# Moving the off-order steps of the transpose-bank rotation, deriving the tail's PSUM banks from the rotation tables, and folding the transpose-ahead helper back into the TensorE period

A Trainium2 kernel in raw Bass, reviewed for correctness before it was run.

## The reference

~~~python
import numpy as np
import jax
import jax.numpy as jnp
def _softmax(x, axis=-1):
    return jax.nn.softmax(x, axis=axis)
def _gelu(x):
    return jax.nn.gelu(x, approximate=True)
def _silu(x):
    return jax.nn.silu(x)
def _sigmoid(x):
    return jax.nn.sigmoid(x)
def _layernorm(x, axis=-1, eps=1e-05):
    m = jnp.mean(x, axis=axis, keepdims=True)
    v = jnp.var(x, axis=axis, keepdims=True)
    return (x - m) / jnp.sqrt(v + eps)
def _scatter_add(tgt, idx, src, axis=0):
    return tgt.at[idx].add(src)
def _segment_sum(src, seg, n):
    return jax.ops.segment_sum(src, seg, n)
kernel_name = 'mk_rec_standalone_d1_rec_r8_2bf238'
def setup_inputs(seed: int=0):
    np.random.seed(seed)
    _w = jnp.asarray
    def _rec_inputs():
        import jax
        import jax.numpy as jnp
        _rk = jax.random.key(seed)
        r_behavior_emb = -0.000161372 + 0.999968 * jax.random.normal(jax.random.fold_in(_rk, 1), (512, 200, 128), jnp.float32)
        r_candidate_emb = 0.00222621 + 0.99962 * jax.random.normal(jax.random.fold_in(_rk, 2), (512, 128), jnp.float32)
        return (r_behavior_emb, r_candidate_emb)
    r_behavior_emb, r_candidate_emb = _rec_inputs()
    def _L0_rec_setup():
        import jax, jax.numpy as jnp
        import numpy as np
        B, S, E = (512, 200, 128)
        ATT_H, MLP_H = (128, 256)
        def _glorot(key, shape):
            fan_in, fan_out = (shape[0], shape[1])
            lim = np.sqrt(6.0 / (fan_in + fan_out)).astype(np.float32)
            return jax.random.uniform(key, shape, jnp.float32, -lim, lim)
        key = jax.random.key(seed)
        ks = jax.random.split(key, 10)
        return {'behavior_emb': jax.random.normal(ks[0], (B, S, E), jnp.float32), 'candidate_emb': jax.random.normal(ks[1], (B, E), jnp.float32), 'fc1_w': _glorot(ks[2], (2 * E, ATT_H)), 'fc1_b': jnp.zeros((ATT_H,), jnp.float32), 'fc2_w': _glorot(ks[3], (ATT_H, 1)), 'fc2_b': jnp.zeros((1,), jnp.float32), 'mlp1_w': _glorot(ks[4], (2 * E, MLP_H)), 'mlp1_b': jnp.zeros((MLP_H,), jnp.float32), 'mlp2_w': _glorot(ks[5], (MLP_H, 1)), 'mlp2_b': jnp.zeros((1,), jnp.float32)}
    _L0_rec_all = _L0_rec_setup()
    _L0_rec_in = {k: v for k, v in _L0_rec_all.items() if k in ('fc1_w', 'fc1_b', 'fc2_w', 'fc2_b', 'mlp1_w', 'mlp1_b', 'mlp2_w', 'mlp2_b')}
    del _L0_rec_all
    return {'r_behavior_emb': r_behavior_emb, 'r_candidate_emb': r_candidate_emb, 'L0_rec_fc1_w': _L0_rec_in['fc1_w'], 'L0_rec_fc1_b': _L0_rec_in['fc1_b'], 'L0_rec_fc2_w': _L0_rec_in['fc2_w'], 'L0_rec_fc2_b': _L0_rec_in['fc2_b'], 'L0_rec_mlp1_w': _L0_rec_in['mlp1_w'], 'L0_rec_mlp1_b': _L0_rec_in['mlp1_b'], 'L0_rec_mlp2_w': _L0_rec_in['mlp2_w'], 'L0_rec_mlp2_b': _L0_rec_in['mlp2_b']}
def reference(r_behavior_emb, r_candidate_emb, L0_rec_fc1_w, L0_rec_fc1_b, L0_rec_fc2_w, L0_rec_fc2_b, L0_rec_mlp1_w, L0_rec_mlp1_b, L0_rec_mlp2_w, L0_rec_mlp2_b):
    import jax
    import jax.numpy as jnp
    def _L0_rec_ref(behavior_emb, candidate_emb, fc1_w, fc1_b, fc2_w, fc2_b, mlp1_w, mlp1_b, mlp2_w, mlp2_b):
        import jax, jax.numpy as jnp
        import numpy as np
        B, S, E = (512, 200, 128)
        ATT_H, MLP_H = (128, 256)
        def _glorot(key, shape):
            fan_in, fan_out = (shape[0], shape[1])
            lim = np.sqrt(6.0 / (fan_in + fan_out)).astype(np.float32)
            return jax.random.uniform(key, shape, jnp.float32, -lim, lim)
        W_b, W_c = (fc1_w[:E], fc1_w[E:])
        h = jax.nn.relu(jnp.einsum('bse,eh->bsh', behavior_emb, W_b) + (candidate_emb @ W_c)[:, None, :] + fc1_b)
        scores = jnp.einsum('bsh,h->bs', h, fc2_w[:, 0]) + fc2_b[0]
        attn = jax.nn.softmax(scores, axis=-1)
        user_interest = jnp.einsum('bse,bs->be', behavior_emb, attn)
        x = jnp.concatenate([user_interest, candidate_emb], axis=1)
        z = jax.nn.relu(x @ mlp1_w + mlp1_b)
        logit = (z @ mlp2_w + mlp2_b)[:, 0]
        return logit
    y = _L0_rec_ref(r_behavior_emb, r_candidate_emb, L0_rec_fc1_w, L0_rec_fc1_b, L0_rec_fc2_w, L0_rec_fc2_b, L0_rec_mlp1_w, L0_rec_mlp1_b, L0_rec_mlp2_w, L0_rec_mlp2_b)
    return y
_drawn_inputs = setup_inputs
def setup_inputs(seed=0):
    import zlib
    import numpy as np
    out = dict(_drawn_inputs(seed))
    spreads = {'L0_rec_fc1_b': (0.0, 0.8), 'L0_rec_mlp1_b': (0.0, 0.1)}
    factors = {}
    for name, (base, spread) in spreads.items():
        noise = np.random.default_rng([zlib.crc32(name.encode()), seed]).standard_normal(out[name].shape)
        drawn = base * np.exp(spread * noise) if base else spread * noise
        out[name] = jnp.asarray(drawn.astype(out[name].dtype))
    for name, factor in factors.items():
        out[name] = (out[name] * factor).astype(out[name].dtype)
    return out
~~~

## The kernel before

This version passed the check below.

~~~python
from contextlib import ExitStack
import concourse.bass as bass
from concourse import mybir
F32 = mybir.dt.float32
F32R = mybir.dt.float32r
ALU = mybir.AluOpType
ACT = mybir.ActivationFunctionType
AX = mybir.AxisListType
P = 128
PARTS = 8
GROUPS = [4, 4, 4, 4, 3, 3, 3]
NG = len(GROUPS)
STARTS = [sum(GROUPS[:k]) for k in range(NG)]
X_BUFS = 4
SCALAR_TILES = [5, 2, 2, 1, 1, 1, 0]
BY_SCALAR = sum(SCALAR_TILES)
BY_POOL = 21 - BY_SCALAR
SUMMED = 4
SPLIT_BUFS = 4
Z_BANKS = 3
Z_SHORT = (1, 27)
T_SHORT = (19, 21)
T_BANKS = 3
Q = 32
PIECES = 3
WARM_UP = 7
AHEAD = 3
LOW_AHEAD = 2
TAIL = 4
def rotation(n, short):
    count = X_BUFS * NG
    slots = list(range(n))
    for g in range(n, 2 * count):
        by_age = sorted(range(n), key=lambda b: max(i for i, used in enumerate(slots) if used == b))
        slots.append(by_age[1 if g % count in short else 0])
    assert slots[:count] == slots[count:]
    used = [next(d for d in range(1, count) if slots[count + g - d] == slots[g]) for g in range(count)]
    return slots[:count], used
ROTATION = {"split": rotation(SPLIT_BUFS, ()), "z": rotation(Z_BANKS, Z_SHORT), "xt": rotation(T_BANKS, T_SHORT)}
def slot(q, k, buffers):
    return ROTATION[buffers][0][q * NG + k]
def back(q, k, buffers):
    return ROTATION[buffers][1][q * NG + k]
FIRST_COLS = {"ident": P, "row_mask": 3 * P // PARTS, "fold": Q, "row_first": P // PARTS, "same_row": P,
              "w_b": P, "w_c": P, "b1": 1, "f2": 1, "b2": 1}
LATER_COLS = {"w_mlp": 4 * P, "b_mlp": 2, "w_out": 2, "b_out": 1}
def attention_pooling_kernel(nc, behavior, candidate, first, later, out):
    B, S, E = behavior.shape
    H = P
    assert E == P and S % PARTS == 0
    TILES = S // PARTS
    ROWS = P // PARTS
    CHUNKS = B // ROWS
    NB = B // P
    assert sum(GROUPS) == TILES and CHUNKS % X_BUFS == 0 and X_BUFS == 4
    RUN = (TILES + 1) // 2
    RUN_START = [0, TILES - RUN]
    FIRST_RUN_GROUPS = next(k for k in range(NG) if STARTS[k] >= RUN)
    PART_CHUNKS = [(0, CHUNKS - TAIL), (CHUNKS - TAIL, CHUNKS)]
    CAND_PARTS = [(0, 1), (1, NB)]
    DIRECT = BY_SCALAR + BY_POOL
    assert TILES - DIRECT == SUMMED == P // Q and STARTS[5] < DIRECT < STARTS[6]
    behavior_v = behavior.rearrange("(c r) (a t) e -> c (r a) (t e)", r=ROWS, a=PARTS)
    with ExitStack() as ctx:
        def sb(name, shape, dt=F32):
            return ctx.enter_context(nc.sbuf_tensor(name, shape, dt))
        def sem(name):
            return ctx.enter_context(nc.semaphore(name))
        x = [sb(f"x{i}", [P, TILES * E]) for i in range(X_BUFS)]
        xh = [sb(f"xh{i}", [P, 4 * P], F32R) for i in range(SPLIT_BUFS)]
        xl = [sb(f"xl{i}", [P, 4 * P], F32R) for i in range(SPLIT_BUFS)]
        hidden = [sb(f"hidden{i}", [P, TILES, P]) for i in range(2)]
        scores = [sb(f"scores{i}", [P, RUN * Q]) for i in range(2)]
        part_max = sb("part_max", [P, Q])
        part_max_t = sb("part_max_t", [P, Q])
        row_max_t = sb("row_max_t", [P, Q // PARTS])
        row_max_wide = sb("row_max_wide", [P, Q])
        row_max = sb("row_max", [P, Q])
        exp_bias = [sb(f"exp_bias{i}", [P, 1]) for i in range(2)]
        weights = [sb(f"weights{i}", [P, TILES]) for i in range(2)]
        weights_by_row = [sb(f"weights_by_row{i}", [P, TILES, 2 * ROWS]) for i in range(2)]
        weighted = [sb(f"weighted{i}", [P, DIRECT * E]) for i in range(2)]
        weight_sums = sb("weight_sums", [P, CHUNKS, 2])
        pooled4 = sb("pooled4", [P, P])
        pooled_t = sb("pooled_t", [P, B])
        cand = sb("cand", [P, NB, E])
        cand_t = sb("cand_t", [P, B])
        first_sb = sb("first_sb", [P, sum(FIRST_COLS.values())])
        later_sb = sb("later_sb", [P, sum(LATER_COLS.values())])
        def part_of(tile, cols, name):
            names = list(cols)
            at = sum(cols[n] for n in names[:names.index(name)])
            return tile[:, at:at + cols[name]]
        ident, row_mask, fold, row_first, same_row, w_b, w_c, b1, f2, b2 = (
            part_of(first_sb, FIRST_COLS, n) for n in FIRST_COLS)
        w_mlp, b_mlp, w_out, b_out = (part_of(later_sb, LATER_COLS, n) for n in LATER_COLS)
        w_mlp = w_mlp.rearrange("p (n h) -> p n h", n=2)
        pair_half = [slice(0, ROWS), slice(ROWS, 2 * ROWS)]
        pair_mask = [row_mask[:, ROWS:3 * ROWS], row_mask[:, 0:2 * ROWS]]
        row_mask = row_mask[:, ROWS:2 * ROWS]
        w_hi = sb("w_hi", [P, H], F32R)
        w_lo = sb("w_lo", [P, H], F32R)
        f2_col = sb("f2_col", [P, 2 * Q])
        ones = sb("ones", [P, P])
        neg_bias = sb("neg_bias", [P, B])
        neg_f2 = sb("neg_f2", [P, 1])
        bias_f2 = sb("bias_f2", [P, B])
        shift_sel = sb("shift_sel", [P, CHUNKS, ROWS])
        shift = sb("shift", [P, CHUNKS])
        sums = sb("sums", [P, CHUNKS])
        inv_sums = sb("inv_sums", [P, CHUNKS])
        inv_sel = sb("inv_sel", [P, CHUNKS, ROWS])
        pooled_n = sb("pooled_n", [P, B])
        z_all = sb("z_all", [P, 2, B])
        logit = sb("logit", [P, 2, B // (P // Q)])
        quarter = [(b - a) * ROWS // (P // Q) for a, b in PART_CHUNKS]
        xt_ps = [ctx.enter_context(nc.psum_tensor(f"xt_ps{i}", [P, 512], F32)) for i in range(T_BANKS)]
        z_ps = [ctx.enter_context(nc.psum_tensor(f"z_ps{i}", [P, 512], F32)) for i in range(Z_BANKS)]
        s_ps = ctx.enter_context(nc.psum_tensor("s_ps", [P, 512], F32))
        u_ps = ctx.enter_context(nc.psum_tensor("u_ps", [P, 512], F32))
        mlp_ps = [[xt_ps[0], xt_ps[2]], [s_ps, u_ps]]
        logit_ps = xt_ps[1]
        inverse_ps = [z_ps[0], z_ps[1]]
        last_pair_ps = z_ps[2]
        last = (X_BUFS - 1, NG - 1)
        pass
        x_piece = [sem(f"x_piece{i}") for i in range(PIECES)]
        x_loaded = [sem(f"x_loaded{i}") for i in range(X_BUFS)]
        x_rest_loaded = [sem(f"x_rest_loaded{i}") for i in range(X_BUFS)]
        first_loaded = sem("first_loaded")
        cand_loaded = [sem(f"cand_loaded{i}") for i in range(2)]
        later_loaded = sem("later_loaded")
        ones_made = sem("ones_made")
        f2_col_made = sem("f2_col_made")
        part_max_cleared = sem("part_max_cleared")
        w_hi_made = sem("w_hi_made")
        w_lo_made = sem("w_lo_made")
        cand_t_done = sem("cand_t_done")
        cand_t_copied = sem("cand_t_copied")
        bias_done = sem("bias_done")
        setup_step = sem("setup_step")
        neg_f2_made = sem("neg_f2_made")
        bias_f2_made = sem("bias_f2_made")
        shift_done = sem("shift_done")
        shift_made = sem("shift_made")
        transposed = sem("transposed")
        xh_made = sem("xh_made")
        xl_made = sem("xl_made")
        z_done = sem("z_done")
        hidden_made = sem("hidden_made")
        scores_done = sem("scores_done")
        softmax_step = sem("softmax_step")
        weights_made = sem("weights_made")
        scalar_weighted = sem("scalar_weighted")
        rows_cleared = sem("rows_cleared")
        pool_step = sem("pool_step")
        last_masked = sem("last_masked")
        pooled4_copied = sem("pooled4_copied")
        pooled_t_done = sem("pooled_t_done")
        u_free = sem("u_free")
        pooled_done = sem("pooled_done")
        mlp_step = sem("mlp_step")
        row_sums_done = sem("row_sums_done")
        inv_done = sem("inv_done")
        z_all_done = sem("z_all_done")
        z_all_relu = sem("z_all_relu")
        logit_done = sem("logit_done")
        logit_made = sem("logit_made")
        stored = sem("stored")
        SOFTMAX_STEPS = 7
        POOL_STEPS = 7
        OFFLOADED = CHUNKS - 2
        BIAS_STEP = 3
        SUM_STEP = (0, 4)
        SHIFT_STEP = (0, 5)
        FIRST = 3
        def periods(eng, body):
            for c in range(FIRST):
                body(c, c % X_BUFS, c)
            with eng.Fori(0, (CHUNKS - FIRST - 1) // X_BUFS) as turn:
                for j in range(FIRST, FIRST + X_BUFS):
                    body(turn * X_BUFS + j, j % X_BUFS, FIRST)
            body(CHUNKS - 1, (CHUNKS - 1) % X_BUFS, CHUNKS - 1)
        def hidden_view(buf, k):
            return hidden[buf][:, STARTS[k]:STARTS[k] + GROUPS[k], :].rearrange("p t (b s) -> p t b s", s=PARTS)
        def score_runs(buf):
            return scores[buf][:, :].rearrange("p (t r) -> p r t", r=Q)[:, 0:2, :]
        block = ctx.enter_context(nc.Block())
        @block.sync
        def _(sp):
            cuts = [0, *(STARTS[k] * E for k in range(1, PIECES + 1)), DIRECT * E, TILES * E]
            arrivals = [*x_piece, x_loaded[0], x_rest_loaded[0]]
            candidate_v = candidate.rearrange("(n p) e -> p n e", p=P)
            for i, arrived in enumerate(arrivals):
                sp.dma_start(x[0][:, cuts[i]:cuts[i + 1]], behavior_v[0, :, cuts[i]:cuts[i + 1]]).then_inc(arrived, 16)
                if i in (0, 2):
                    a, b = CAND_PARTS[i // 2]
                    sp.dma_start(cand[:, a:b, :], candidate_v[:, a:b, :]).then_inc(cand_loaded[i // 2], 16)
            cut = DIRECT * E
            for c in range(1, X_BUFS):
                if c == 2:
                    sp.dma_start(later_sb[:, :], later).then_inc(later_loaded, 16)
                sp.dma_start(x[c][:, 0:cut], behavior_v[c, :, 0:cut]).then_inc(x_loaded[c], 16)
                sp.dma_start(x[c][:, cut:], behavior_v[c, :, cut:]).then_inc(x_rest_loaded[c], 16)
            with sp.Fori(0, CHUNKS // X_BUFS - 1) as turn:
                for j in range(X_BUFS):
                    c = turn * X_BUFS + (X_BUFS + j)
                    sp.wait_ge(scalar_weighted, (c + (1 - X_BUFS)) * BY_SCALAR)
                    sp.wait_ge(pool_step, (c - X_BUFS) * POOL_STEPS + 2)
                    sp.dma_start(x[j][:, 0:cut], behavior_v[c, :, 0:cut]).then_inc(x_loaded[j], 16)
                    sp.wait_ge(pooled_done, c + (2 - X_BUFS))
                    sp.dma_start(x[j][:, cut:], behavior_v[c, :, cut:]).then_inc(x_rest_loaded[j], 16)
            for part, (a, b) in enumerate(PART_CHUNKS):
                sp.wait_ge(logit_made, part + 1)
                sp.dma_start(out[a * ROWS:b * ROWS].rearrange("(g n) -> g n", g=P // Q),
                             logit[0:P:Q, part, 0:quarter[part]]).then_inc(stored, 16)
            sp.wait_ge(stored, 2 * 16)
        @block.gpsimd
        def _(pool):
            nc.gpsimd.memset(ones[:, :], 1.0).then_inc(ones_made, 1)
            for buf in range(2):
                nc.gpsimd.memset(weights_by_row[buf][:, :, :], 0.0).then_inc(rows_cleared, 1)
            pool.wait_ge(rows_cleared, 2)
            pool.wait_ge(first_loaded, 16)
            def mask_weights(c, buf, a):
                n = TILES - a
                pool.wait_ge(weights_made, c * 2 + 2)
                if not (isinstance(c, int) and c == 0):
                    pool.wait_ge(pooled_done, c)
                nc.gpsimd.tensor_tensor(
                    weights_by_row[buf][:, a:TILES, pair_half[buf]],
                    weights[buf][:, a:TILES].unsqueeze(2).to_broadcast([P, n, ROWS]),
                    row_mask.unsqueeze(1).to_broadcast([P, n, ROWS]), ALU.mult).then_inc(pool_step, 1)
            def weight_rows(c, q):
                done = c * POOL_STEPS
                tiles = weighted[q % 2]
                mask_weights(c, q % 2, DIRECT)
                nc.gpsimd.tensor_tensor(
                    tiles[:, BY_SCALAR * E:DIRECT * E].rearrange("p (t e) -> p t e", e=E),
                    x[q][:, BY_SCALAR * E:DIRECT * E].rearrange("p (t e) -> p t e", e=E),
                    weights[q % 2][:, BY_SCALAR:DIRECT].unsqueeze(2).to_broadcast([P, BY_POOL, E]),
                    ALU.mult).then_inc(pool_step, 1)
                def add(to, of, n):
                    nc.gpsimd.tensor_tensor(tiles[:, to * E:(to + n) * E], tiles[:, to * E:(to + n) * E],
                                            tiles[:, of * E:(of + n) * E], ALU.add).then_inc(pool_step, 1)
                pool.wait_ge(pool_step, done + 2)
                add(BY_SCALAR, BY_SCALAR + 4, 4)
                pool.wait_ge(pool_step, done + 3)
                add(BY_SCALAR, BY_SCALAR + 8, 1)
                pool.wait_ge(scalar_weighted, c * BY_SCALAR + 8)
                add(0, 4, 4)
                pool.wait_ge(pool_step, done + 5)
                add(0, BY_SCALAR, 4)
                pool.wait_ge(scalar_weighted, c * BY_SCALAR + BY_SCALAR)
                pool.wait_ge(pool_step, done + 6)
                add(0, 8, 4)
            for c in range(2):
                weight_rows(c, c)
            with pool.Fori(0, (OFFLOADED - 2) // X_BUFS) as turn:
                for j in range(2, 2 + X_BUFS):
                    weight_rows(turn * X_BUFS + j, j % X_BUFS)
            mask_weights(OFFLOADED, OFFLOADED % 2, 0)
        @block.scalar
        def _(act):
            act.dma_start(first_sb[:, :], first).then_inc(first_loaded, 16)
            act.wait_ge(setup_step, 1)
            nc.scalar.copy(part_max[:, :], f2_col[:, 0:Q]).then_inc(part_max_cleared, 1)
            act.wait_ge(first_loaded, 16)
            nc.scalar.copy(w_hi[:, :], w_b).then_inc(w_hi_made, 1)
            nc.scalar.mul(neg_f2[:, :], f2, -1.0).then_inc(neg_f2_made, 1)
            def copy_candidates(part):
                a, b = CAND_PARTS[part]
                act.wait_ge(cand_t_done, part + 1)
                nc.scalar.copy(cand_t[:, a * P:b * P], s_ps[:, a * P:b * P]).then_inc(cand_t_copied, 1)
            def high_half(c, q, k, early):
                w = GROUPS[k] * P
                act.wait_ge(transposed, c * NG + (k + 1))
                if not early:
                    act.wait_ge(z_done, c * NG + (k + 1 - back(q, k, "split")))
                nc.scalar.copy(xh[slot(q, k, "split")][:, 0:w],
                               xt_ps[slot(q, k, "xt")][:, 0:w]).then_inc(xh_made, 1)
            def exponents(c, buf, early):
                act.wait_ge(softmax_step, c * SOFTMAX_STEPS + SOFTMAX_STEPS)
                if not early:
                    act.wait_ge(pool_step, (c - 2) * POOL_STEPS + 2)
                runs = score_runs(buf)
                nc.scalar.activation(weights[buf][:, 0:RUN], runs[:, 0, :], ACT.Exp, bias=exp_bias[buf][:, :],
                                     accum_out=weight_sums[:, c, 0:1]).then_inc(weights_made, 1)
                skip = 2 * RUN - TILES
                nc.scalar.activation(weights[buf][:, RUN:TILES], runs[:, 1, skip:RUN], ACT.Exp,
                                     bias=exp_bias[buf][:, :],
                                     accum_out=weight_sums[:, c, 1:2]).then_inc(weights_made, 1)
            def weight_tiles(c, q, a, b):
                if a == 0 and b > 0:
                    act.wait_ge(weights_made, c * 2 + 2)
                    if not (isinstance(c, int) and c == 0):
                        act.wait_ge(pooled_done, c)
                for t in range(a, b):
                    nc.scalar.mul(weighted[q % 2][:, t * E:(t + 1) * E], x[q][:, t * E:(t + 1) * E],
                                  weights[q % 2][:, t:t + 1]).then_inc(scalar_weighted, 1)
            def copy_pooled4(c, bank):
                act.wait_ge(pooled_done, c + 2)
                nc.scalar.copy(pooled4[:, :], bank[:, 0:P]).then_inc(pooled4_copied, 2)
            def copy_pooled_t(c, bank):
                act.wait_ge(pooled_t_done, c + 1)
                nc.scalar.copy(pooled_t[:, bass.ds((c - 1) * ROWS, 2 * ROWS)],
                               bank[:, P:P + 2 * ROWS]).then_inc(u_free, 2)
            def bias_times_f2():
                act.wait_ge(setup_step, 3)
                act.wait_ge(neg_f2_made, 1)
                nc.scalar.mul(bias_f2[:, :], neg_bias[:, :], neg_f2[:, :]).then_inc(bias_f2_made, 1)
            def relu(part, m):
                a, b = PART_CHUNKS[part]
                act.wait_ge(z_all_done, 2 * part + m + 1)
                nc.scalar.activation(z_all[:, m, a * ROWS:b * ROWS], mlp_ps[part][m][:, 0:(b - a) * ROWS], ACT.Relu,
                                     bias=b_mlp[:, m:m + 1]).then_inc(z_all_relu, 1)
            high_half(0, 0, 0, True)
            copy_candidates(0)
            high_half(0, 0, 1, True)
            high_half(0, 0, 2, True)
            def period(c, q, phase):
                for k in range(NG):
                    if phase == 0 and k == 0:
                        copy_candidates(1)
                    if k + AHEAD < NG:
                        high_half(c, q, k + AHEAD, phase == 0 and k + AHEAD < SPLIT_BUFS)
                    elif phase != CHUNKS - 1:
                        high_half(c + 1, (q + 1) % X_BUFS, k + AHEAD - NG, False)
                    if phase == 0 and k == 2:
                        bias_times_f2()
                    if k == 1 and phase >= 3 and (q - 3) % 2 == 1:
                        copy_pooled4(c - 3, u_ps)
                    if k == 4 and phase >= 3 and (q - 3) % 2 == 1:
                        copy_pooled_t(c - 3, u_ps)
                    if phase >= 2:
                        weight_tiles(c - 2, (q + 2) % X_BUFS, sum(SCALAR_TILES[:k]), sum(SCALAR_TILES[:k + 1]))
                    if k == 5 and phase >= 1:
                        exponents(c - 1, (q + 1) % 2, phase <= 2)
            periods(act, period)
            copy_pooled4(CHUNKS - 3, u_ps)
            copy_pooled_t(CHUNKS - 3, u_ps)
            exponents(CHUNKS - 1, (CHUNKS - 1) % 2, False)
            copy_pooled4(CHUNKS - 1, last_pair_ps)
            relu(0, 0)
            copy_pooled_t(CHUNKS - 1, last_pair_ps)
            relu(0, 1)
            relu(1, 0)
            relu(1, 1)
        @block.vector
        def _(dve):
            nc.vector.memset(f2_col[:, :], 0.0).then_inc(setup_step, 1)
            dve.wait_ge(first_loaded, 16)
            dve.wait_ge(setup_step, 1)
            nc.vector.tensor_copy(f2_col[:, Q:Q + 1], f2).then_inc(f2_col_made, 1)
            dve.wait_ge(w_hi_made, 1)
            nc.vector.tensor_tensor(w_lo[:, :], w_b, w_hi[:, :].bitcast(F32), ALU.subtract).then_inc(w_lo_made, 1)
            def negative_bias(part):
                a, b = (n * P for n in CAND_PARTS[part])
                dve.wait_ge(bias_done, part + 1)
                nc.vector.tensor_scalar(neg_bias[:, a:b], u_ps[:, a:b], b1, -1.0,
                                        ALU.add, ALU.mult).then_inc(setup_step, 1)
            def shifts():
                dve.wait_ge(shift_done, 1)
                nc.vector.tensor_tensor(shift_sel[:, :, :], u_ps[:, :].rearrange("p (c r) -> p c r", r=ROWS),
                                        row_mask.unsqueeze(1).to_broadcast([P, CHUNKS, ROWS]), ALU.mult).then_inc(u_free, 1)
                dve.wait_ge(u_free, 1)
                nc.vector.reduce_sum(shift[:, :], shift_sel[:, :, :], axis=AX.X).then_inc(setup_step, 1)
                dve.wait_ge(setup_step, 4)
                nc.vector.tensor_scalar(shift[:, :], shift[:, :], b2, None, ALU.add).then_inc(shift_made, 1)
            def low_half(c, q, k):
                w = GROUPS[k] * P
                h = xh[slot(q, k, "split")][:, 0:w]
                dve.wait_ge(xh_made, c * NG + (k + 1))
                nc.vector.tensor_tensor(xl[slot(q, k, "split")][:, 0:w], xt_ps[slot(q, k, "xt")][:, 0:w],
                                        h.bitcast(F32), ALU.subtract).then_inc(xl_made, 1)
            def biased_max(c, q, k, early):
                t = GROUPS[k]
                dve.wait_ge(z_done, c * NG + (k + 1))
                if k == 0 and not early:
                    dve.wait_ge(scores_done, c - 1)
                z = z_ps[slot(q, k, "z")][:, 0:t * P].rearrange("p (t b s) -> p t b s", b=ROWS, s=PARTS)
                nb = neg_bias[:, bass.ds(c * ROWS, ROWS)].unsqueeze(1).unsqueeze(3)
                nc.vector.tensor_tensor(hidden_view(q % 2, k), z, nb.to_broadcast([P, t, ROWS, PARTS]),
                                        ALU.max).then_inc(hidden_made, 1)
            def softmax(c, buf, step, early):
                done = c * SOFTMAX_STEPS + step
                if step == 0:
                    dve.wait_ge(scores_done, c + 1)
                    if not early:
                        dve.wait_ge(weights_made, c * 2 - 2)
                    op = nc.vector.transpose(scores[buf][:, :], s_ps[:, 0:RUN * Q])
                else:
                    dve.wait_ge(softmax_step, done)
                if step == 1:
                    if early:
                        dve.wait_ge(part_max_cleared, 1)
                    op = nc.vector.tensor_reduce(part_max[:, 0:1], score_runs(buf), axis=AX.XY, op=ALU.max)
                if step == 2:
                    op = nc.vector.transpose(part_max_t[:, :], part_max[:, :])
                if step == 3:
                    op = nc.vector.tensor_reduce(row_max_t[:, :], part_max_t[:, :].rearrange("p (b s) -> p b s", s=PARTS),
                                                 axis=AX.X, op=ALU.max)
                if step == 4:
                    op = nc.vector.tensor_copy(row_max_wide[:, :].rearrange("p (b s) -> p b s", s=PARTS),
                                               row_max_t[:, :].unsqueeze(2).to_broadcast([P, Q // PARTS, PARTS]))
                if step == 5:
                    op = nc.vector.transpose(row_max[:, :], row_max_wide[:, :])
                if step == 6:
                    own = shift[:, bass.ds(c, 1)]
                    op = nc.vector.scalar_tensor_tensor(exp_bias[buf][:, :], row_max[:, 0:1], own, own,
                                                        ALU.add, ALU.subtract, reverse1=True)
                op.then_inc(softmax_step, 1)
            def inverses(part, step):
                a, b = PART_CHUNKS[part]
                row_sums = inverse_ps[part]
                if step == 0:
                    dve.wait_ge(weights_made, 2 * b)
                    op = nc.vector.tensor_tensor(sums[:, a:b], weight_sums[:, a:b, 0], weight_sums[:, a:b, 1], ALU.add)
                if step == 1:
                    dve.wait_ge(row_sums_done, part + 1)
                    op = nc.vector.reciprocal(inv_sums[:, a:b], row_sums[:, 0:b - a])
                if step == 2:
                    dve.wait_ge(mlp_step, 4 * part + 2)
                    op = nc.vector.tensor_tensor(
                        inv_sel[:, a:b, :], inv_sums[:, a:b].unsqueeze(2).to_broadcast([P, b - a, ROWS]),
                        row_first.unsqueeze(1).to_broadcast([P, b - a, ROWS]), ALU.mult)
                op.then_inc(mlp_step, 1)
            def normalise(part):
                a, b = PART_CHUNKS[part]
                inv = inverse_ps[part]
                dve.wait_ge(inv_done, part + 1)
                dve.wait_ge(u_free, b + 1)
                nc.vector.tensor_tensor(pooled_n[:, a * ROWS:b * ROWS], inv[:, 0:(b - a) * ROWS],
                                        pooled_t[:, a * ROWS:b * ROWS], ALU.mult).then_inc(mlp_step, 1)
            low_half(0, 0, 0)
            low_half(0, 0, 1)
            negative_bias(0)
            dve.wait_ge(setup_step, 2)
            def period(c, q, phase):
                for k in range(NG):
                    if phase == 0 and k == BIAS_STEP:
                        negative_bias(1)
                    if k + LOW_AHEAD < NG:
                        low_half(c, q, k + LOW_AHEAD)
                    elif phase != CHUNKS - 1:
                        low_half(c + 1, (q + 1) % X_BUFS, k + LOW_AHEAD - NG)
                    if phase >= 1 and 1 <= k <= 4:
                        softmax(c - 1, (q + 1) % 2, 2 * (k - 1), phase <= 2)
                    biased_max(c, q, k, phase < 2)
                    if phase >= 1 and 1 <= k <= 3:
                        softmax(c - 1, (q + 1) % 2, 2 * (k - 1) + 1, phase <= 2)
                    if phase == SHIFT_STEP[0] and k == SHIFT_STEP[1]:
                        shifts()
                    if phase == CHUNKS - 1 and k == 4:
                        inverses(0, 0)
            periods(dve, period)
            last = CHUNKS - 1
            inverses(0, 1)
            inverses(0, 2)
            for step in range(SOFTMAX_STEPS):
                softmax(last, last % 2, step, False)
            normalise(0)
            def mask_last(run):
                a, b = [0, RUN, TILES][run:run + 2]
                buf = last % 2
                dve.wait_ge(weights_made, 2 * last + 1 + run)
                if run == 0:
                    dve.wait_ge(pooled_done, last)
                nc.vector.tensor_tensor(
                    weights_by_row[buf][:, a:b, pair_half[buf]],
                    weights[buf][:, a:b].unsqueeze(2).to_broadcast([P, b - a, ROWS]),
                    row_mask.unsqueeze(1).to_broadcast([P, b - a, ROWS]), ALU.mult).then_inc(last_masked, 1)
            mask_last(0)
            mask_last(1)
            for step in range(3):
                inverses(1, step)
            normalise(1)
            for part in range(2):
                dve.wait_ge(logit_done, part + 1)
                nc.vector.tensor_scalar(logit[:, part, 0:quarter[part]], logit_ps[:, 0:quarter[part]], b_out, None,
                                        ALU.add).then_inc(logit_made, 1)
        @block.tensor
        def _(pe):
            def transpose(c, q, k, loaded, early):
                if loaded is not None:
                    pe.wait_ge(loaded[0], loaded[1])
                if not early:
                    pe.wait_ge(xl_made, c * NG + (k + 1 - back(q, k, "xt")))
                for j in range(GROUPS[k]):
                    t = STARTS[k] + j
                    op = nc.tensor.transpose(xt_ps[slot(q, k, "xt")][:, j * P:(j + 1) * P],
                                             x[q][:, t * E:(t + 1) * E], ident)
                op.then_inc(transposed, 1)
            def products(c, q, k, early):
                w = GROUPS[k] * P
                s = slot(q, k, "split")
                z = z_ps[slot(q, k, "z")][:, 0:w]
                pe.wait_ge(xl_made, c * NG + (k + 1))
                if not early:
                    pe.wait_ge(hidden_made, c * NG + (k + 1 - back(q, k, "z")))
                nc.tensor.matmul(z, w_hi[:, :], xh[s][:, 0:w], start=True, stop=False)
                nc.tensor.matmul(z, w_lo[:, :], xh[s][:, 0:w], start=False, stop=False)
                nc.tensor.matmul(z, w_hi[:, :], xl[s][:, 0:w], start=False, stop=True).then_inc(z_done, 1)
            def score(c, buf, r, first):
                if first:
                    pe.wait_ge(f2_col_made, 1)
                pe.wait_ge(hidden_made, c * NG + (NG if r == 1 else FIRST_RUN_GROUPS))
                if r == 0 and not first:
                    pe.wait_ge(softmax_step, c * SOFTMAX_STEPS - (SOFTMAX_STEPS - 1))
                for g in range(P // Q):
                    op = nc.tensor.matmul(
                        s_ps[g * Q:(g + 1) * Q, 0:RUN * Q].rearrange("p (t s) -> p t s", s=Q),
                        f2_col[:, Q - r:2 * Q - r],
                        hidden[buf][:, RUN_START[r]:RUN_START[r] + RUN, g * Q:(g + 1) * Q],
                        start=(r == 0), stop=(r == 1), tile_position=(0, g * Q))
                if r == 1:
                    op.then_inc(scores_done, 1)
            def sum_tile(bank, g, weights_ap, rows_ap, start, stop):
                return nc.tensor.matmul(bank[g * Q:(g + 1) * Q, 0:P], weights_ap, rows_ap,
                                        start=start, stop=stop, tile_position=(0, g * Q))
            def weighted_sum(c, q):
                buf = q % 2
                pe.wait_ge(pool_step, c * POOL_STEPS + POOL_STEPS)
                if buf == 0:
                    pe.wait_ge(u_free, c + 1)
                for g in range(SUMMED):
                    t = DIRECT + g
                    sum_tile(u_ps, g, weights_by_row[buf][:, t, :], x[q][:, t * E:(t + 1) * E], buf == 0, False)
                for g in range(SUMMED):
                    op = sum_tile(u_ps, g, pair_mask[buf], weighted[buf][:, g * E:(g + 1) * E], False, buf == 1)
                op.then_inc(pooled_done, 1)
            def weighted_sum_alone(c):
                buf = c % 2
                if buf == 0:
                    pe.wait_ge(pool_step, OFFLOADED * POOL_STEPS + 1)
                    pe.wait_ge(hidden_made, CHUNKS * NG)
                for t in range(TILES):
                    if buf == 1 and t in (0, RUN):
                        pe.wait_ge(last_masked, 1 + (t == RUN))
                    op = sum_tile(last_pair_ps, t % SUMMED, weights_by_row[buf][:, t, :],
                                  x[c % X_BUFS][:, t * E:(t + 1) * E], buf == 0 and t < SUMMED,
                                  buf == 1 and t >= TILES - SUMMED)
                op.then_inc(pooled_done, 1)
            def transpose_sums(c, bank):
                pe.wait_ge(pooled4_copied, c + 1)
                nc.tensor.matmul(bank[:, P:P + 2 * ROWS], pooled4[:, :], fold, start=True,
                                 stop=True).then_inc(pooled_t_done, 2)
            def shift_sums():
                pe.wait_ge(bias_f2_made, 1)
                nc.tensor.matmul(u_ps[:, :], ones[:, :], bias_f2[:, :], start=True, stop=True).then_inc(shift_done, 1)
            def row_sums(part):
                a, b = PART_CHUNKS[part]
                pe.wait_ge(mlp_step, 4 * part + 1)
                nc.tensor.matmul(inverse_ps[part][:, 0:b - a], same_row, sums[:, a:b],
                                 start=True, stop=True).then_inc(row_sums_done, 1)
            def spread_inverses(part):
                a, b = PART_CHUNKS[part]
                pe.wait_ge(mlp_step, 4 * part + 3)
                nc.tensor.matmul(inverse_ps[part][:, 0:(b - a) * ROWS], ones[:, :],
                                 inv_sel[:, a:b, :].rearrange("p c r -> p (c r)"),
                                 start=True, stop=True).then_inc(inv_done, 1)
            def mlp_candidates(part, m):
                a, b = (n * ROWS for n in PART_CHUNKS[part])
                if part == 0 and m == 0:
                    pe.wait_ge(later_loaded, 16)
                if part == 1 and m == 0:
                    pe.wait_ge(softmax_step, (CHUNKS - 1) * SOFTMAX_STEPS + 1)
                if part == 1 and m == 1:
                    pe.wait_ge(u_free, OFFLOADED + 1)
                nc.tensor.matmul(mlp_ps[part][m][:, 0:b - a], w_mlp[:, 1, m * P:(m + 1) * P], cand_t[:, a:b],
                                 start=True, stop=False)
            def mlp_pooled(part, m):
                a, b = (n * ROWS for n in PART_CHUNKS[part])
                pe.wait_ge(mlp_step, 4 * part + 4)
                nc.tensor.matmul(mlp_ps[part][m][:, 0:b - a], w_mlp[:, 0, m * P:(m + 1) * P], pooled_n[:, a:b],
                                 start=False, stop=True).then_inc(z_all_done, 1)
            def logits(part):
                if part == 1:
                    pe.wait_ge(logit_made, 1)
                for m in range(2):
                    pe.wait_ge(z_all_relu, 2 * part + m + 1)
                    for g in range(P // Q):
                        op = nc.tensor.matmul(logit_ps[g * Q:g * Q + 1, 0:quarter[part]], w_out[:, m:m + 1],
                                              z_all[:, m, bass.ds(PART_CHUNKS[part][0] * ROWS + g * quarter[part],
                                                                  quarter[part])],
                                              start=(m == 0), stop=(m == 1), tile_position=(0, g * Q))
                op.then_inc(logit_done, 1)
            def transpose_candidates(part):
                a, b = CAND_PARTS[part]
                pe.wait_ge(cand_loaded[part], 16)
                for n in range(a, b):
                    op = nc.tensor.transpose(s_ps[:, n * P:(n + 1) * P], cand[:, n, :], ident)
                op.then_inc(cand_t_done, 1)
            def bias_products(part):
                a, b = (n * P for n in CAND_PARTS[part])
                pe.wait_ge(cand_t_copied, part + 1)
                if part > 0:
                    pe.wait_ge(setup_step, 2)
                nc.tensor.matmul(u_ps[:, a:b], w_c, cand_t[:, a:b], start=True, stop=True).then_inc(bias_done, 1)
            pe.wait_ge(ones_made, 1)
            for n in range(WARM_UP):
                op = nc.tensor.matmul(z_ps[0][:, 0:P], ones[:, :], ones[:, :], start=True, stop=True)
            op.then_inc(pooled_done, 1)
            pe.wait_ge(first_loaded, 16)
            transpose(0, 0, 0, (x_piece[0], 16), True)
            transpose_candidates(0)
            transpose(0, 0, 1, (x_piece[1], 16), True)
            bias_products(0)
            transpose(0, 0, 2, (x_piece[2], 16), True)
            pe.wait_ge(w_lo_made, 1)
            def loads(c, q):
                return (c + (X_BUFS - q)) * (16 // X_BUFS)
            def transpose_ahead(c, q, k, phase):
                if k + AHEAD < NG:
                    arrived = None
                    if phase == 0 and k == 0:
                        arrived = (x_loaded[0], 16)
                    if k + AHEAD == 5:
                        arrived = (x_rest_loaded[q], loads(c, q))
                    transpose(c, q, k + AHEAD, arrived, False)
                elif phase != CHUNKS - 1:
                    nq = (q + 1) % X_BUFS
                    transpose(c + 1, nq, k + AHEAD - NG,
                              (x_loaded[nq], loads(c + 1, nq)) if k == NG - AHEAD else None, False)
            def period(c, q, phase):
                for k in range(NG):
                    products(c, q, k, phase == 0 and k < Z_BANKS)
                    late = False
                    if not late:
                        transpose_ahead(c, q, k, phase)
                    if k == 0 and phase >= 3:
                        weighted_sum(c - 3, (q + 1) % X_BUFS)
                    if k == 0 and phase >= 1:
                        score(c - 1, (q + 1) % 2, 1, False)
                    if k == 5:
                        score(c, q % 2, 0, phase == 0)
                    if late:
                        transpose_ahead(c, q, k, phase)
                    if k == 3 and phase >= 3 and (q - 3) % 2 == 1:
                        transpose_sums(c - 3, u_ps)
                    if k == 4 and phase == CHUNKS - 1:
                        mlp_candidates(0, 0)
                    if phase == 0 and k == 0:
                        transpose_candidates(1)
                    if phase == 0 and k == 1:
                        bias_products(1)
                    if phase == SUM_STEP[0] and k == SUM_STEP[1]:
                        shift_sums()
                    if phase == CHUNKS - 1 and k == 5:
                        row_sums(0)
            periods(pe, period)
            last = CHUNKS - 1
            mlp_candidates(0, 1)
            weighted_sum(last - 2, (last - 2) % X_BUFS)
            score(last, last % 2, 1, False)
            spread_inverses(0)
            transpose_sums(last - 2, u_ps)
            mlp_candidates(1, 0)
            weighted_sum_alone(last - 1)
            mlp_candidates(1, 1)
            weighted_sum_alone(last)
            row_sums(1)
            mlp_pooled(0, 0)
            transpose_sums(last, last_pair_ps)
            spread_inverses(1)
            mlp_pooled(0, 1)
            for m in range(2):
                mlp_pooled(1, m)
            logits(0)
            logits(1)
def layout_constants():
    import numpy as np
    p = np.arange(P)[:, None]
    rows = np.arange(P // PARTS)[None, :]
    row_mask = p // PARTS == rows
    zeros = np.zeros_like(row_mask)
    each = [p == p.T, np.concatenate([zeros, row_mask, zeros], axis=1), p % Q == np.arange(Q)[None, :],
            row_mask & (p % PARTS == 0), p // PARTS == p.T // PARTS]
    return [m.astype(np.float32) for m in each]
def kernel(r_behavior_emb, r_candidate_emb, L0_rec_fc1_w, L0_rec_fc1_b, L0_rec_fc2_w, L0_rec_fc2_b,
           L0_rec_mlp1_w, L0_rec_mlp1_b, L0_rec_mlp2_w, L0_rec_mlp2_b):
    import numpy as np
    import concourse.bacc as bacc
    from concourse.bass_utils import run_bass_kernel_spmd
    def column(v):
        v = np.asarray(v).reshape(-1)
        return np.broadcast_to(v, (P, 1)) if v.size == 1 else v.reshape(-1, P).T
    fc1_w, mlp1_w = np.asarray(L0_rec_fc1_w), np.asarray(L0_rec_mlp1_w)
    first = np.concatenate([*layout_constants(), fc1_w[:P], fc1_w[P:], column(L0_rec_fc1_b),
                            column(L0_rec_fc2_w), column(L0_rec_fc2_b)], axis=1)
    later = np.concatenate([mlp1_w[:P], mlp1_w[P:], column(L0_rec_mlp1_b), column(L0_rec_mlp2_w),
                            column(L0_rec_mlp2_b)], axis=1)
    arrays = {"behavior": r_behavior_emb, "candidate": r_candidate_emb, "first": first, "later": later}
    arrays = {f"in_{name}": np.ascontiguousarray(a) for name, a in arrays.items()}
    nc = bacc.Bacc("TRN2", target_bir_lowering=False, num_devices=1)
    args = [nc.dram_tensor(name, a.shape, mybir.dt.from_np(a.dtype), kind="ExternalInput").ap()
            for name, a in arrays.items()]
    args.append(nc.dram_tensor("out_logit", (r_behavior_emb.shape[0],), F32, kind="ExternalOutput").ap())
    attention_pooling_kernel(nc, *args)
    r = run_bass_kernel_spmd(nc, [arrays], core_ids=[0])
    return r.results[0]["out_logit"]
~~~

## The change

The three transpose banks are handed out oldest first, except at two steps of the 28-step cycle; the change moves those two steps from 19 and 21 to 5 and 7. The banks that the tail reuses for the MLP, the logits, the inverses and the last pair of pooled rows are now looked up from the final chunk's rotation instead of being written as literals, with an assertion on the choice. The helper `transpose_ahead` and its unused `late` switch are folded into `period`, keeping the instruction order.

~~~diff
--- before.py
+++ after.py
@@ -18,9 +18,9 @@
 SUMMED = 4
 SPLIT_BUFS = 4
 Z_BANKS = 3
 Z_SHORT = (1, 27)
-T_SHORT = (19, 21)
+T_SHORT = (5, 7)
 T_BANKS = 3
 Q = 32
 PIECES = 3
 WARM_UP = 7
@@ -117,14 +117,15 @@
         xt_ps = [ctx.enter_context(nc.psum_tensor(f"xt_ps{i}", [P, 512], F32)) for i in range(T_BANKS)]
         z_ps = [ctx.enter_context(nc.psum_tensor(f"z_ps{i}", [P, 512], F32)) for i in range(Z_BANKS)]
         s_ps = ctx.enter_context(nc.psum_tensor("s_ps", [P, 512], F32))
         u_ps = ctx.enter_context(nc.psum_tensor("u_ps", [P, 512], F32))
-        mlp_ps = [[xt_ps[0], xt_ps[2]], [s_ps, u_ps]]
-        logit_ps = xt_ps[1]
-        inverse_ps = [z_ps[0], z_ps[1]]
-        last_pair_ps = z_ps[2]
-        last = (X_BUFS - 1, NG - 1)
-        pass
+        last_xt = [slot(X_BUFS - 1, k, "xt") for k in range(NG)]
+        last_z = [slot(X_BUFS - 1, k, "z") for k in range(NG)]
+        mlp_ps = [[xt_ps[last_xt[4]], xt_ps[last_xt[5]]], [s_ps, u_ps]]
+        logit_ps = xt_ps[last_xt[6]]
+        inverse_ps = [z_ps[last_z[3]], z_ps[last_z[6]]]
+        last_pair_ps = z_ps[last_z[5]]
+        assert len(set(last_xt[4:7])) == 3 and last_z[3] not in last_z[4:7] and last_z[5] != last_z[6]
         x_piece = [sem(f"x_piece{i}") for i in range(PIECES)]
         x_loaded = [sem(f"x_loaded{i}") for i in range(X_BUFS)]
         x_rest_loaded = [sem(f"x_rest_loaded{i}") for i in range(X_BUFS)]
         first_loaded = sem("first_loaded")
@@ -609,34 +610,28 @@
             transpose(0, 0, 2, (x_piece[2], 16), True)
             pe.wait_ge(w_lo_made, 1)
             def loads(c, q):
                 return (c + (X_BUFS - q)) * (16 // X_BUFS)
-            def transpose_ahead(c, q, k, phase):
-                if k + AHEAD < NG:
-                    arrived = None
-                    if phase == 0 and k == 0:
-                        arrived = (x_loaded[0], 16)
-                    if k + AHEAD == 5:
-                        arrived = (x_rest_loaded[q], loads(c, q))
-                    transpose(c, q, k + AHEAD, arrived, False)
-                elif phase != CHUNKS - 1:
-                    nq = (q + 1) % X_BUFS
-                    transpose(c + 1, nq, k + AHEAD - NG,
-                              (x_loaded[nq], loads(c + 1, nq)) if k == NG - AHEAD else None, False)
             def period(c, q, phase):
                 for k in range(NG):
                     products(c, q, k, phase == 0 and k < Z_BANKS)
-                    late = False
-                    if not late:
-                        transpose_ahead(c, q, k, phase)
+                    if k + AHEAD < NG:
+                        arrived = None
+                        if phase == 0 and k == 0:
+                            arrived = (x_loaded[0], 16)
+                        if k + AHEAD == 5:
+                            arrived = (x_rest_loaded[q], loads(c, q))
+                        transpose(c, q, k + AHEAD, arrived, False)
+                    elif phase != CHUNKS - 1:
+                        nq = (q + 1) % X_BUFS
+                        transpose(c + 1, nq, k + AHEAD - NG,
+                                  (x_loaded[nq], loads(c + 1, nq)) if k == NG - AHEAD else None, False)
                     if k == 0 and phase >= 3:
                         weighted_sum(c - 3, (q + 1) % X_BUFS)
                     if k == 0 and phase >= 1:
                         score(c - 1, (q + 1) % 2, 1, False)
                     if k == 5:
                         score(c, q % 2, 0, phase == 0)
-                    if late:
-                        transpose_ahead(c, q, k, phase)
                     if k == 3 and phase >= 3 and (q - 3) % 2 == 1:
                         transpose_sums(c - 3, u_ps)
                     if k == 4 and phase == CHUNKS - 1:
                         mlp_candidates(0, 0)
~~~

## The check

The check is the build for the chip, then a run in the instruction-level simulator with its race detector on. The run must end, and the outputs must be finite and agree with the reference within bounds. The ways it can end:

A. it passes
B. a data race: two accesses to the same memory (SBUF, PSUM or DRAM) that nothing orders, a PSUM bank conflict among them
C. a semaphore race: a wait that different increments can meet, or an increment or clear that is not ordered with a wait and can change what the wait sees
D. deadlock or hang: instructions wait on each other for ever, whether the build finds the cycle, the simulator stops, or the run times out
E. NaN or inf turns up in an output or on the way
F. wrong values: finite, but they differ from the reference by more than the check allows
G. a read of memory that was never written or still holds another tile's data, or an access out of bounds
H. the build refuses the kernel: no space, an operand or instruction that the hardware rules do not allow, or a check of the builder such as low-precision accumulation
I. the chip stops the program with an error

## The review, before the run

**The rotation itself.** With `T_SHORT = (5, 7)` and three banks, steps 0 to 10 get 0,1,2,0,1,0,2,0,1,2,0. From step 8 the order is plain 1,2,0, so step 25 gets 0, 26 gets 1 and 27 gets 2. Step 28 then takes bank 0, and steps 33 and 35 repeat the two exceptions. `assert slots[:count] == slots[count:]` holds. The distances are 2 at steps 5 and 7, 4 at steps 6 and 8, and 3 elsewhere.

**Overwriting a transpose bank (highest risk).** PE writes, ACT reads in `high_half`, then DVE reads in `low_half` after `xh_made`. PE waits for `xl_made` at `c * NG + (k + 1 - back(q, k, "xt"))`, which counts exactly through the bank's previous user. In chunk 0:
- Step 3 waits for 1 and step 4 for 2.
- Step 5 waits for 4, and bank 0 was last used by group 3.
- Step 6 waits for 3, and bank 2 was last used by group 2.
- Step 7 (q=1, k=0) waits for 7 − 1 = 6, and bank 0 was last used by group 5.

Only DVE increments `xl_made`, in group order, so the count identifies the group. The ACT read is ordered transitively. The three `early` transposes are still the first use of three different banks.

**Deadlock at distance 2 (least trusted place).** The short steps now fall in chunk 0, among the setup work.
- PE period 2 issues step 5 and needs `low_half(3)`. That is in DVE period 1, before `negative_bias(1)`.
- PE period 4 issues step 7 and needs `low_half(5)`. That is in DVE period 3, after `negative_bias(1)`, which waits for `bias_done` 2.
- PE issues that product in its period 1, fed by `copy_candidates(1)` at the start of ACT period 0 and `transpose_candidates(1)` in PE period 0.
- ACT's `high_half` of group 5 precedes `bias_times_f2()` in ACT period 2, so it does not wait on `setup_step` 3.
- `shift_sums()` comes after step 7 on PE.

Every wait points to work issued earlier, so there is no cycle. In later trips q=0 has the same parity as the former q=2. `copy_pooled4` at k=1 waits on PE's k=0 work, which precedes the needed transpose.

**Tail banks.** The final chunk gives `last_xt` = [2,0,1,2,0,1,2] and `last_z` = [0,1,2,0,1,2,1]; both halves of the assertion hold.
- `inverse_ps` is still z banks 0 and 1, and `last_pair_ps` is still 2.
- `mlp_ps[0][0]` is still xt bank 0. At k=4 of the last period, `products` has waited for group 4's `xl_made`. The last transpose was issued at k=3 into bank 2, so nothing cuts into the open accumulation.
- `mlp_ps[0][1]` is now bank 1 and `logit_ps` bank 2, swapped from before. Both are first written after `products` of group 6 waited for 32·7 = 224, so all ACT and DVE reads are finished.
- The Trainium skill's PSUM page says a `first_mm` clears written-bits over a bank and the quadrants it touches. Bank 0, 1 and 2 groups are separate, so none clears another's.

**Unwritten reads.** DVE reads `logit_ps[:, 0:quarter[part]]` on all partitions, though logits fill only rows 0, 32, 64 and 96. Bank 2 was last filled by group 6's three transposes, 384 columns on 128 partitions, covering columns 0 to 111. The other rows hold finite data and are not stored.

**z bank release.** `row_sums(0)` uses z bank 0, last read by `biased_max` of group 3. It waits for `mlp_step` 1, which DVE increments after `biased_max` of group 4. `weighted_sum_alone` waits for `hidden_made` at 224.

**Control flow.** `late` was always false, so the inlined block has the same order and the same `arrived` conditions. Removing the outer `last` is harmless: the vector and tensor blocks define their own. Shapes, dtypes, numerics, DMA and semaphore increments do not change; the affected wait values do.

Chances: A 95%, B 1.5%, C 0.5%, D 1.2%, E 0.3%, F 0.6%, G 0.4%, H 0.4%, I 0.1%.

Forecast: A

## The result

The version passed the check.

## An earlier try

An earlier version of this change failed with a data race:

~~~text
PsumBankConflict: PSUM bank conflict (core 0): PE WRITE(xt_ps0) and the earlier Activation READ(xt_ps0) both use PSUM bank 0, partitions 0-31, and nothing orders them: the earlier instruction is Activation instruction #673 and engine PE is only synchronized with Activation instructions through #670. Two engines may not access one 2048-byte PSUM bank within the same 32-partition quadrant at the same time, reads included and whether or not their bytes overlap (here partitions 0-127 on Activation and 0-127 on PE): the bank is one single-ported RAM per partition and the hardware does not arbitrate. On trn2 the NEFF runs to completion and NRT reports TRAINIUM_NC_ERROR_TYPE_PSUM_COLLISION (NRT_EXEC_COMPLETED_WITH_ERR, code 1004), a colliding read can return corrupted data and a colliding Activation or DVE write is mostly dropped; measured for every pairing of a PE write, an Activation read or write and a DVE read or write in one block, clean across quadrants and across banks. Order the two with a semaphore wait, or put them on different banks. (neuron-cc's scheduler fences such pairs, in a pass concourse does not run; Tile serializes the accesses to each PSUM bank.)
[cut]
~~~

From that version to this one:

~~~diff
--- before.py
+++ after.py
@@ -19,7 +19,7 @@
 SPLIT_BUFS = 4
 Z_BANKS = 3
 Z_SHORT = (1, 27)
-T_SHORT = (0, 26)
+T_SHORT = (5, 7)
 T_BANKS = 3
 Q = 32
 PIECES = 3
@@ -118,12 +118,13 @@
         z_ps = [ctx.enter_context(nc.psum_tensor(f"z_ps{i}", [P, 512], F32)) for i in range(Z_BANKS)]
         s_ps = ctx.enter_context(nc.psum_tensor("s_ps", [P, 512], F32))
         u_ps = ctx.enter_context(nc.psum_tensor("u_ps", [P, 512], F32))
-        mlp_ps = [[xt_ps[0], xt_ps[2]], [s_ps, u_ps]]
-        logit_ps = xt_ps[1]
-        inverse_ps = [z_ps[0], z_ps[1]]
-        last_pair_ps = z_ps[2]
-        last = (X_BUFS - 1, NG - 1)
-        pass
+        last_xt = [slot(X_BUFS - 1, k, "xt") for k in range(NG)]
+        last_z = [slot(X_BUFS - 1, k, "z") for k in range(NG)]
+        mlp_ps = [[xt_ps[last_xt[4]], xt_ps[last_xt[5]]], [s_ps, u_ps]]
+        logit_ps = xt_ps[last_xt[6]]
+        inverse_ps = [z_ps[last_z[3]], z_ps[last_z[6]]]
+        last_pair_ps = z_ps[last_z[5]]
+        assert len(set(last_xt[4:7])) == 3 and last_z[3] not in last_z[4:7] and last_z[5] != last_z[6]
         x_piece = [sem(f"x_piece{i}") for i in range(PIECES)]
         x_loaded = [sem(f"x_loaded{i}") for i in range(X_BUFS)]
         x_rest_loaded = [sem(f"x_rest_loaded{i}") for i in range(X_BUFS)]
@@ -610,32 +611,26 @@
             pe.wait_ge(w_lo_made, 1)
             def loads(c, q):
                 return (c + (X_BUFS - q)) * (16 // X_BUFS)
-            def transpose_ahead(c, q, k, phase):
-                if k + AHEAD < NG:
-                    arrived = None
-                    if phase == 0 and k == 0:
-                        arrived = (x_loaded[0], 16)
-                    if k + AHEAD == 5:
-                        arrived = (x_rest_loaded[q], loads(c, q))
-                    transpose(c, q, k + AHEAD, arrived, False)
-                elif phase != CHUNKS - 1:
-                    nq = (q + 1) % X_BUFS
-                    transpose(c + 1, nq, k + AHEAD - NG,
-                              (x_loaded[nq], loads(c + 1, nq)) if k == NG - AHEAD else None, False)
             def period(c, q, phase):
                 for k in range(NG):
                     products(c, q, k, phase == 0 and k < Z_BANKS)
-                    late = False
-                    if not late:
-                        transpose_ahead(c, q, k, phase)
+                    if k + AHEAD < NG:
+                        arrived = None
+                        if phase == 0 and k == 0:
+                            arrived = (x_loaded[0], 16)
+                        if k + AHEAD == 5:
+                            arrived = (x_rest_loaded[q], loads(c, q))
+                        transpose(c, q, k + AHEAD, arrived, False)
+                    elif phase != CHUNKS - 1:
+                        nq = (q + 1) % X_BUFS
+                        transpose(c + 1, nq, k + AHEAD - NG,
+                                  (x_loaded[nq], loads(c + 1, nq)) if k == NG - AHEAD else None, False)
                     if k == 0 and phase >= 3:
                         weighted_sum(c - 3, (q + 1) % X_BUFS)
                     if k == 0 and phase >= 1:
                         score(c - 1, (q + 1) % 2, 1, False)
                     if k == 5:
                         score(c, q % 2, 0, phase == 0)
-                    if late:
-                        transpose_ahead(c, q, k, phase)
                     if k == 3 and phase >= 3 and (q - 3) % 2 == 1:
                         transpose_sums(c - 3, u_ps)
                     if k == 4 and phase == CHUNKS - 1:
~~~

## Which parts matter

Each of these was run through the same check:

- the change without its part at lines 22 to 22 (from `T_SHORT = (19, 21)`) of the kernel before: passed the check
- the change without its part at lines 121 to 126 (from `mlp_ps = [[xt_ps[0], xt_ps[2]], [s_ps, u_ps]]`) of the kernel before: passed the check
- the change without its part at lines 613 to 624 (from `def transpose_ahead(c, q, k, phase):`) of the kernel before: passed the check

## Why

**The transpose banks.** With `T_SHORT = (5, 7)` the 28-step cycle begins 0,1,2,0,1,0,2,0,1,2,0 and then runs in plain order. The distance to a bank's previous user is 2 at steps 5 and 7, 4 at steps 6 and 8, and 3 elsewhere. PE waits with `pe.wait_ge(xl_made, c * NG + (k + 1 - back(q, k, "xt")))`, and `back` comes from the same table as `slot`. In the first cycle:
- Step 5 waits for 4, and bank 0's last user is group 3.
- Step 6 waits for 3, and bank 2's last user is group 2.
- Step 7 waits for 6, and bank 0's last user is group 5.

`low_half` raises `xl_made` only after waiting for `xh_made`, so the ACT read of that group is covered too. A fixed distance of 3 would have let step 5 through at count 3, before group 3 was read (not run).

**No cycle at the short steps.** In period 0, PE issues step 5 at k=2 and it needs `low_half` of group 3, which DVE issues at k=1, before `negative_bias(1)`. PE issues step 7 at k=4 and it needs `low_half` of group 5. DVE issues that at k=3, after `negative_bias(1)`, whose product PE issued at k=1. Each wait in these two chains points at work issued earlier.

**The tail bank, where the earlier try broke.** `mlp_candidates(0, 0)` has no wait on its xt bank. It is issued at k=4 of the last period, after `products` waited for `xl_made` 31·7+5 = 222. So only group 4's bank is known to be free, and groups 5 and 6 may still be read.

With `T_SHORT = (0, 26)` the last chunk gets [0,1,2,0,1,0,2]. Group 5 sits in bank 0, and the literal `mlp_ps` also named `xt_ps[0]` for this matmul.

The tool's numbers fit. Count ACT's `dma_start` as instruction 1, count every turn of the loop, and leave waits and loop control out:
- Setup and the three leading `high_half` calls with one candidate copy give 8.
- Periods 0, 1 and 2 give 9, 9 and 21.
- Periods 3 to 30 give 28·21 plus 14·2 for the pooled copies, 616.
- That is 663 before period 31.

In period 31, `high_half` of group 3 and five multiplies take 664 to 669. Group 4's `high_half` is #670, two multiplies follow, and group 5's is #673. The message says PE is synchronized through #670 and that the read is #673.

With (5, 7), and also with (19, 21), the last chunk gets [2,0,1,2,0,1,2]. Group 4 owns bank 0, so literal and lookup agree on that matmul. The lookup swaps only `mlp_ps[0][1]` and `logit_ps`. Both are first written after `products` of group 6 waited for 224, by which point the `high_half` and `low_half` reads of all three banks are done.

**What the runs decide.** The new rotation with literal banks passed, so the lookup is not what makes this version correct. The old rotation with the lookup passed, and keeping the helper passed; `late` was always false.

**z banks.** The lookup yields [0,1,2,0,1,2,1], so `inverse_ps` and `last_pair_ps` are unchanged.

**Not settled.** (0, 26) with the lookup was not run. There group 4 gets bank 1, the assertion holds, and this conflict should disappear. No run shows whether the new steps are faster.

## On a chip

The page "PSUM — Partial Sum Buffer" of the Trainium skill says the hardware does not arbitrate two engines on one bank and quadrant, so safety on a chip rests on the same semaphore waits that the simulator accepted. No chip run is shown, and neither timing nor any gain from the moved steps is supported by anything shown.

## The review in hindsight

The review forecast A and was right. The deciding step was working out `last_xt` = [2,0,1,2,0,1,2] and setting it against the wait that covers the early matmul's bank: "At k=4 of the last period, `products` has waited for group 4's `xl_made`." That is the comparison which separates this version from the earlier try, where group 5 held the bank being written.

It also saw that `mlp_ps[0][1]` and `logit_ps` trade banks and that both are written only after `xl_made` reaches 224. The run that kept the helper also passed, which fits its reading that the inlined helper keeps the order.

One weakness is in the ranking. It marked overwriting a transpose bank as the highest risk, yet that is guarded by a `back` value computed from the same table; its least trusted place, deadlock at distance 2, it traced correctly. The early `mlp_candidates(0, 0)` has no wait of its own on its bank and is safe because that bank is group 4's. With literal banks that guard is thin, as the earlier try showed.

## What to carry to other kernels

When a buffer rotation changes, recompute which slot each of the last steps gets, and check every later reuse of those slots that was written as a literal. For a reuse issued before the rotation has drained, name the exact count already waited for and confirm that every engine's last access to the slot lies within it. Waits derived from the rotation table follow such a change; hard-coded bank choices do not, so derive both from one table, and still check the counts and the order of issue.
